# A change to a kernel

A Trainium2 kernel in raw Bass. Each change is traced through the code before it is run; then its result is given, and at the end why.

## The inputs

From the reference program:

~~~python
kernel_name = 'mk_gps_d1_gnn_r8_761aa2'
~~~

The reference program's inputs, by name, type and shape:

~~~text
x: float32 [1250, 512]
src: int32 [20000]
dst: int32 [20000]
L0_gnn_W_self: float32 [512, 512]
L0_gnn_W_neigh: float32 [512, 512]
L0_gnn_b: float32 [512]
L0_mix_Wq: float32 [512, 512]
L0_mix_bq: float32 [512]
L0_mix_Wk: float32 [512, 512]
L0_mix_bk: float32 [512]
L0_mix_Wv: float32 [512, 512]
L0_mix_bv: float32 [512]
L0_mix_Wo: float32 [512, 512]
L0_mix_bo: float32 [512]
L0_mix_bn_scale: float32 [512]
L0_mix_bn_bias: float32 [512]
L0_mix_bn_mean: float32 [512]
L0_mix_bn_var: float32 [512]
L0_ffn_Wq: float32 [512, 512]
L0_ffn_bq: float32 [512]
L0_ffn_Wk: float32 [512, 512]
L0_ffn_bk: float32 [512]
L0_ffn_Wv: float32 [512, 512]
L0_ffn_bv: float32 [512]
L0_ffn_Wo: float32 [512, 512]
L0_ffn_bo: float32 [512]
L0_ffn_g1: float32 [512]
L0_ffn_beta1: float32 [512]
L0_ffn_g2: float32 [512]
L0_ffn_beta2: float32 [512]
L0_ffn_Wg: float32 [512, 8]
L0_ffn_bg: float32 [8]
L0_ffn_W1: float32 [8, 512, 256]
L0_ffn_b1: float32 [8, 256]
L0_ffn_W2: float32 [8, 256, 512]
L0_ffn_b2: float32 [8, 512]
~~~

## The kernel

This version passes the check below. Parts that the changes do not touch are left out, as marked.

~~~python
import concourse.bass as bass
from concourse import mybir
from contextlib import ExitStack
F32 = mybir.dt.float32
F32R = mybir.dt.float32r
BF16 = mybir.dt.bfloat16
F16 = mybir.dt.float16
I32 = mybir.dt.int32
U32 = mybir.dt.uint32
ALU = mybir.AluOpType
ACT = mybir.ActivationFunctionType
AX = mybir.AxisListType
N, D, E = 1250, 512, 20000
P = 128
T = -(-N // P)
NP = T * P
KC = D // P
PIECES = [(0, 512), (512, 1024), (1024, NP)]
COUNT_PIECES = [(0, 512), (512, 1024), (1024, NP + 2)]
CE = 125
# ... lines 21 to 26 stand in the diff
BIG = 10000.0
def rows(t):
    return min(P, N - t * P)
def cols(t):
    return slice(t * P, t * P + rows(t))
def gps_layer(nc, x, src, dst, w_all, mix_bq, mix_bv, mix_rows, ffn_bq, ffn_bk, ffn_rows,
              wg, bg, b1, b2, out):
    ctx = ExitStack()
    with ctx:
# ... lines 36 to 38 left out
        def place(name, shape, dt, offset):
            return nc.alloc_sbuf_tensor_at(name, shape, dt, offset=offset)
        def region(size):
            o = at[0]
# ... lines 43 to 49 stand in the diff
                n *= s
# ... lines 51 to 57 stand in the diff
        rows_b = place("rows_b", [P, T, D], F32, r_b)
        mask = place("mask", [P, NE, NP], BF16, r_b)
        w_h = place("w_h", [P, 2, KC, D], F32R, r_w)
        w_l = place("w_l", [P, 2, KC, D], F32R, r_w + 16384)
        stage = place("stage", [P, KC, D], F32, r_stage)
        acc = place("acc", [P, T, D], F32, r_acc)
        prob = place("prob", [P, 2, NP], F32, r_p)
        adj_h = place("adj_h", [P, NP], F32R, r_p)
        adj_l = place("adj_l", [P, NP], F32R, r_p + 5120)
        tmp = place("tmp", [P, 2, NP], F32, r_p)
        row_c = place("row_c", [P, 6, D], F32, r_rows)
# ... lines 69 to 75 left out
        iota16 = place("iota16", [P, NP], F16, o); o += 2560
        bv_rep_h = place("bv_rep_h", [P, KC, P], F32R, o); o += 2048
        bv_rep_l = place("bv_rep_l", [P, KC, P], F32R, o); o += 2048
        edge_i = place("edge_i", [CP, 4, CE], I32, o)
# ... lines 80 to 88 stand in the diff
        ident = small("ident", [P, P], F32)
        ones = small("ones", [P, P], F32)
        zero16 = small("zero16", [P, D], BF16)
        edge_t = small("edge_t", [CE, 2, CH + 1], F32)
# ... lines 93 to 96 left out
        rs = small("rs", [P, T], F32)
        nr = small("nr", [P, T], F32)
        rdeg = small("rdeg", [P, T], F32)
        z_mix = small("z_mix", [P, T], F32)
# ... lines 101 to 109 stand in the diff
        tile_lo = small("tile_lo", [T, 2], F32)
        span = small("span", [T, 4], F32)
        span_i = small("span_i", [T, 2], I32)
        diag = place("diag", [CP, 4, CP], F32, r_w)
# ... lines 114 to 116 left out
        wg_h = place("wg_h", [P, KC, P], F32R, r_b + 20480)
        wg_l = place("wg_l", [P, KC, P], F32R, r_b + 22528)
        wg_f = place("wg_f", [P, KC, P], F32, r_b + 24576)
        lg_t = place("lg_t", [NE, NP], F32, r_b + 26624)
        oh_t = place("oh_t", [NE, NP], F32R, r_b + 31744)
        b2_f = place("b2_f", [NE, D], F32, r_over + 26048)
        sel = place("sel", [NE, NE, P], F32R, r_b + 36864)
        b2_h = place("b2_h", [NE, D], F32R, r_over + 24000)
        b2_l = place("b2_l", [NE, D], F32R, r_over + 20480)
        lg = place("lg", [P, T, NE], F32, r_over + 22528)
        m8 = place("m8", [P, T, 8], F32, r_over + 22848)
        ix = place("ix", [P, T, 8], U32, r_over + 23168)
# ... lines 129 to 140 stand in the diff
            return ctx.enter_context(nc.semaphore(name))
        filled = {s: sem("filled_" + s) for s in slot}
        drained = {s: sem("drained_" + s) for s in slot}
        jobs, used = {}, {s: 0 for s in slot}
        def book(key, s):
            jobs[key] = (s, used[s])
            used[s] += 1
# ... lines 148 to 169 left out
        for t in range(T):
            book(("o", t), "N%d" % (t % 2))
        for k in range(KC):
            book(("uT", k), "W%d" % (k % 2))
        for t in range(T):
# ... lines 175 to 186 stand in the diff
            book(("tkT", k), "W%d" % (k % 2))
        book("logits", "W0")
        book("lgrows", "N0")
        book("ohT", "W1")
        for e in range(NE):
            book(("mask", e), "W%d" % (e % 2))
        def wait_filled(eng, key):
            s, n = jobs[key]
            eng.wait_ge(filled[s], n + 1)
            return slot[s]
        def wait_drained(eng, key):
            s, n = jobs[key]
            eng.wait_ge(drained[s], n + 1)
# ... lines 200 to 202 left out
        s_stage, s_split, s_scaled = sem("weights_in"), sem("weights_split"), sem("q_weights_scaled")
        s_bq8 = sem("bq_scaled")
        s_setup = sem("setup")
        s_step = sem("vector_step")
        s_ef, s_dg, s_span = sem("edge_floats"), sem("diag_ready"), sem("span_ready")
        s_var, s_sqrt = sem("variance_ready"), sem("sqrt_ready")
        s_rows = sem("normalised_rows")
        s_hi = sem("hi_written")
        s_hot = [sem("onehots_ready%d" % i) for i in range(2)]
        s_hotfree = [sem("onehots_used%d" % i) for i in range(2)]
# ... lines 213 to 223 stand in the diff
        s_gelu, s_hm, s_hh, s_hl = sem("gelu"), sem("hidden_masked"), sem("hidden_hi"), sem("hidden_lo")
        s_hfill = [sem("h_filled%d" % i) for i in range(3)]
        s_y, s_yd, s_hused = sem("y_filled"), sem("y_drained"), sem("hidden_used")
# ... lines 227 to 234 stand in the diff
        STEPS = GROUPS * KC
        R_LN = 2 * KC * (GROUPS - 1) + 2
        HT = NP // 2
        PW = HT // 2
        block = ctx.enter_context(nc.Block())
        @block.sync
        def _(sp):
            sp.dma_start(edge_i[:, 0:2, :], src.rearrange("(j p e) -> p j e", j=2, p=CP)).then_inc(s_edge, 16)
            sp.dma_start(edge_i[:, 2:4, :], dst.rearrange("(j p e) -> p j e", j=2, p=CP)).then_inc(s_edge, 16)
# ... lines 244 to 249 left out
            def unit(u):
                if u:
                    sp.wait_ge(s_split, 2 * u)
                sp.dma_start(stage[:, :, :], w_all[u]).then_inc(s_stage, 16)
            unit(0)
            for i in range(6):
                sp.dma_start(row_c[:, i, :], mix_rows[i:i + 1, :].to_broadcast([P, D])).then_inc(s_rowc, 16)
            for u in range(1, W_Q):
                unit(u)
            sp.wait_ge(s_mixdone, T)
            for i in range(6):
# ... lines 261 to 290 stand in the diff
                sp.wait_ge(s_fin, t + 1)
                sp.dma_start(out[cols(t), :], tok[0:rows(t), t, :]).then_inc(s_out, 16)
            sp.wait_ge(s_out, 16 * T)
        @block.gpsimd
        def _(pool):
            pool.memset(ident[:, :], 0.0).then_inc(s_setup, 1)
            pool.memset(ones[:, :], 1.0).then_inc(s_setup, 1)
            pool.memset(hot_src[:, :, NP:NP + 2], 1.0).then_inc(s_setup, 1)
# ... lines 299 to 312 left out
            for u in range(n_units):
# ... lines 314 to 316 left out
                elif u - 2 in LAST_USE:
                    wait_filled(pool, LAST_USE[u - 2])
                elif u >= 2:
                    n = KC * ((u - 2 - UP) // 2 * 2 + 2)
                    if (u - UP) % 2:
                        pool.wait_ge(s_hused, n)
# ... lines 323 to 328 stand in the diff
                pool.tensor_copy(w_h[:, u % 2], stage[:, :, :]).then_inc(s_split, 1)
# ... lines 330 to 335 stand in the diff
                s, n = jobs[key]
                if n:
                    pe.wait_ge(drained[s], n)
                return slot[s]
            def end(ins, key):
                ins.then_inc(filled[jobs[key][0]], 1)
            def weights(u):
                pe.wait_ge(s_split, 2 * (u + 1))
                return w_h[:, u % 2], w_l[:, u % 2]
            def rows_product(out_ap, ah, al, sl, wh, wl, start=True, stop=True):
                steps = [(a, w, k) for k in range(KC) for a, w in ((ah, wh), (ah, wl), (al, wh))]
                for i, (a, w, k) in enumerate(steps):
                    last = pe.matmul(out_ap, a[:, k, sl], w[:, k, :], start=start and i == 0,
                                     stop=stop and i == len(steps) - 1)
                return last
            def feature_product(out_t, wh, wl, m, ah, al, pieces=PIECES):
                for c0, c1 in pieces:
                    steps = [(a, w, k) for k in range(KC) for a, w in ((ah, wh), (al, wh), (ah, wl))]
                    for i, (a, w, k) in enumerate(steps):
                        last = pe.matmul(out_t[:, c0:c1], w[:, k, m], a[:, k, c0:c1],
                                         start=i == 0, stop=i == len(steps) - 1)
                return last
            def transposes(tag, src_rows, ready):
                for k in range(KC):
                    o_ = begin((tag, k))
                    for t in range(T):
                        if k == 0:
                            ready(t)
                        last = pe.transpose(o_[:, cols(t)], src_rows[0:rows(t), t, k * P:(k + 1) * P],
                                            ident[0:rows(t), 0:rows(t)])
                    end(last, (tag, k))
            def chunk(m):
                return slice(m * P, (m + 1) * P)
# ... lines 369 to 441 left out
            for t in range(T):
                o_ = begin(("score", t))
                for c0, c1 in PIECES:
                    steps = [(a, b, k) for k in range(KC) for a, b in ((0, act_h), (0, act_l), (KC, act_h))]
                    for i, (a, b, k) in enumerate(steps):
                        last = pe.matmul(o_[0:rows(t), c0:c1], big[:, a + k, cols(t)], b[:, k, c0:c1],
                                         start=i == 0, stop=i == len(steps) - 1)
                end(last, ("score", t))
            vh, vl = weights(W_VT)
# ... lines 451 to 457 left out
            for t in range(T):
                last = pe.matmul(o_[0:rows(t), t:t + 1], col_acc[:, cols(t)], ones[:, 0:1], start=True, stop=True)
            end(last, "colsum")
            for m in range(KC):
                wait_drained(pe, ("foldN", m))
            for t in range(T):
                end(rows_product(begin(("o", t))[0:rows(t), :], act_h, act_l, cols(t), fold_h, fold_l), ("o", t))
            transposes("uT", rows_b, lambda t: pe.wait_ge(s_rows, T + t + 1))
            for k in range(KC):
                wait_drained(pe, ("uT", k))
            wh, wl = weights(W_V)
# ... lines 469 to 524 stand in the diff
                wait_drained(pe, ("tkT", k))
            pe.wait_ge(s_route, 2)
            end(feature_product(begin("logits"), wg_h, wg_l, slice(0, P), act_h, act_l), "logits")
            o_ = begin("lgrows")
            wait_drained(pe, "logits")
            for t in range(T):
# ... lines 531 to 542 stand in the diff
                    last = pe.matmul(o_[:, c0:c1], sel[:, e, :], oh_t[:, c0:c1], start=True, stop=True)
                end(last, ("mask", e))
            for s in slot:
                pe.wait_ge(drained[s], used[s])
            def up(n):
                g, j = divmod(n, KC)
                q, half = divmod(g, 2)
                wh, wl = weights(UP + 2 * q)
                for p in range(2):
# ... lines 552 to 554 left out
                    c0 = half * HT + p * PW
                    last = feature_product(hbank[r % 3], wh, wl, chunk(j), act_h[:, :, c0:c0 + PW],
                                           act_l[:, :, c0:c0 + PW], pieces=[(0, PW)])
                    last.then_inc(s_hfill[r % 3], 1)
            def down(n):
                g, j = divmod(n, KC)
                q, half = divmod(g, 2)
                wh, wl = weights(DOWN + 2 * q)
# ... lines 563 to 565 left out
                for i in range(T // 2):
# ... lines 567 to 572 left out
                    for k, (a, w) in enumerate(((hid_h, wh), (hid_h, wl), (hid_l, wh))):
                        last = pe.matmul(o_, a[:, n % 2, sl], w[:, j, :], start=g >= 2 and j == 0 and k == 0,
# ... lines 575 to 585 left out
        def _(act):
# ... lines 587 to 590 left out
                act.activation(rs[:, t0:t1], ve[:, t0:t1], ACT.Sqrt).then_inc(s_sqrt, 1)
            def hi(key, out_ap, in_of, bias=None):
                o_ = wait_filled(act, key)
                if bias is None:
# ... lines 595 to 600 stand in the diff
            for t in range(T):
                hi(("y", t), y_h[0:rows(t), t, :], lambda o_: o_[0:rows(t), :])
            for t in range(T):
                o_ = wait_filled(act, ("hist", t))
# ... lines 605 to 607 left out
                act.activation(counts[:, :], o_[:, 0:NP + 2], ACT.Copy).then_inc(drained["W0"], 1)
# ... lines 609 to 622 left out
            for t in range(T):
# ... lines 624 to 627 left out
                act.activation(prob[0:rows(t), t % 2, 0:N], slot[s][0:rows(t), 0:N], ACT.Exp,
                               bias=nmax[0:rows(t), t:t + 1], accum_out=z_mix[0:rows(t), t:t + 1]) \
                   .then_inc(s_exp, 1)
            for m in range(KC):
                if m == 0:
                    wait_filled(act, ("tT", KC - 1))
                hi(("foldN", m), fold_h[:, m, :], lambda o_: o_[:, :])
            sqrt_of_variance()
            for k in range(KC):
# ... lines 637 to 681 stand in the diff
                o_ = wait_filled(act, ("mask", e))
                act.activation(mask[:, e, :], o_[:, 0:NP], ACT.Copy).then_inc(drained[jobs[("mask", e)][0]], 1)
            hbank = [slot["W1"][:, 1024:1536], slot["N0"], slot["N1"]]
            for r in range(2 * STEPS + 1):
                if r < 2 * STEPS:
# ... lines 687 to 692 left out
                    act.activation(tmp[:, 0, (r % 2) * PW:(r % 2 + 1) * PW], hbank[r % 3][:, 0:PW], ACT.Gelu,
                                   bias=c_b1[:, ft:ft + 1]).then_inc(s_gelu, 1)
# ... lines 695 to 705 left out
        def _(dve):
            chain, his, sq = [0], [0], [0]
            def step(ins):
                ins.then_inc(s_step, 1)
                chain[0] += 1
                dve.wait_ge(s_step, chain[0])
            def lo(key, out_ap, in_of, hi_ap, bias=None):
                o_ = slot[jobs[key][0]]
                his[0] += 1
                dve.wait_ge(s_hi, his[0])
                if bias is None:
                    ins = dve.tensor_tensor(out_ap, in_of(o_), hi_ap.bitcast(F32), ALU.subtract)
                else:
                    ins = dve.scalar_tensor_tensor(out_ap, in_of(o_), bias, hi_ap.bitcast(F32), ALU.add,
                                                   ALU.subtract)
                ins.then_inc(drained[jobs[key][0]], 1)
# ... lines 722 to 858 left out
            def column_sums(t):
# ... lines 860 to 864 left out
                else:
                    ins = dve.scalar_tensor_tensor(col_acc[0:r, 0:N], prob[0:r, t % 2, 0:N], zt[0:r, t:t + 1],
# ... lines 867 to 906 left out
            for t in range(T):
                r = rows(t)
                normalise(rows_b[0:r, t, :], acc[0:r, t, :], t).then_inc(s_rows, 1)
# ... lines 910 to 972 stand in the diff
                step(normalise(own, acc[0:r, t, :], t))
                step(dve.tensor_tensor(own, own, row_c[0:r, 1, :], ALU.add))
                o_ = wait_filled(dve, ("sa", t))
                dve.tensor_tensor(tok[0:r, t, :], o_[0:r, :], own, ALU.add).then_inc(drained[jobs[("sa", t)][0]], 1)
                wait_drained(dve, ("sa", t))
            for t in range(T):
                moments(t, tok[0:rows(t), t, :])
            finish_moments()
# ... lines 981 to 996 stand in the diff
            step(dve.tensor_copy(lg[:, 0:T - 1, :], o_[:, 0:(T - 1) * NE].rearrange("p (t e) -> p t e", e=NE)))
            dve.tensor_copy(lg[0:last_r, T - 1, :], o_[0:last_r, (T - 1) * NE:T * NE]).then_inc(drained["N0"], 1)
            wait_drained(dve, "lgrows")
            for t in range(T):
                r = rows(t)
                step(dve.max(m8[0:r, t, :], lg[0:r, t, :]))
                step(dve.max_index(ix[0:r, t, :], m8[0:r, t, :], lg[0:r, t, :]))
                step(dve.tensor_copy(ixf[0:r, t:t + 1], ix[0:r, t, 0:1]))
                dve.tensor_scalar(oh[0:r, t, :], iota8[0:r, :], ixf[0:r, t:t + 1], None, ALU.is_equal).then_inc(s_route, 1)
# ... lines 1006 to 1017 stand in the diff
                t = half * (T // 2) + i
                r = rows(t)
                dve.tensor_tensor(tok[0:r, t, :], ybank[i][0:r, :], tok[0:r, t, :], ALU.add).then_inc(s_yd, 1)
            def finish_rows(t):
                r = rows(t)
                scaled_norm(tok, t, row_c[0:r, 4, :], acc[0:r, t, :]).then_inc(s_fin, 1)
            ybank = [slot["W0"][:, 0:512], slot["W0"][:, 512:1024], slot["W0"][:, 1024:1536],
                     slot["W1"][:, 0:512], slot["W1"][:, 512:1024]]
            for r in range(2 * STEPS + 1):
                if r < 2 * STEPS:
# ... lines 1028 to 1030 left out
                    c0 = half * HT + (r % 2) * PW
# ... lines 1032 to 1106 left out
~~~

## The check

Each version is built for the chip and then run in the instruction-level simulator with its race detector on. The run must end, and the outputs must be finite and agree with the reference within bounds. A version can fail by a data race, a semaphore race, a deadlock, NaN or inf, wrong values, a read of memory that it has not written, or a refusal by the build. The simulator fills memory that was never written with NaN and refuses most reads of bytes that still belong to an earlier tile.

## Change 1, to the kernel above

~~~diff
--- before.py
+++ after.py
@@ -21,6 +21,7 @@
 CH = E // CE
 CP = CH // 2
 NH, DH = 8, 64
+ZR = 32
 NE, HID = 8, 256
 UNITS = NH * T
 LN_EPS = 1e-5
@@ -43,7 +44,7 @@
             at[0] += -(-size // 32) * 32
             return o
         r_act, r_b, r_w, r_stage = region(40960), region(40960), region(32768), region(8192)
-        r_acc, r_p, r_rows, r_over = region(20480), region(10240), region(12288), region(40960)
+        r_acc, r_rows, r_p, r_over = region(20480), region(12288), region(10240), region(40960)
         def small(name, shape, dt):
             n = 1
             for s in shape[1:]:
@@ -51,7 +52,7 @@
             return place(name, shape, dt, region(n * mybir.dt.size(dt)))
         act_h = place("act_h", [P, KC, NP], F32R, r_act)
         act_l = place("act_l", [P, KC, NP], F32R, r_act + 20480)
-        ctx_rows = place("ctx_rows", [P, T, D], F32, r_act)
+        context_f = place("context_f", [P, KC, NP], F32, r_act + 20480)
         big = place("big", [P, 2 * KC, NP], F32R, r_b)
         y_h = place("y_h", [P, T, D], F32R, r_b)
         y_l = place("y_l", [P, T, D], F32R, r_b + 20480)
@@ -80,9 +81,17 @@
         edge_f = place("edge_f", [CP, 4, CE], F32, o + 2016); o += 4032
         work1 = place("work1", [P, D], F32, o); o += 2048
         assert o <= r_over + 40960
-        val = place("val", [P, T, NH, 3 * DH], BF16, r_over)
-        pt_h = place("pt_h", [P, 2, T, P], F16, r_over + 30720)
-        pt_l = place("pt_l", [P, 2, T, P], F16, r_over + 35840)
+        val_h = place("val_h", [P, T, NH, DH + ZR], F32R, r_p)
+        val_l = place("val_l", [P, T, NH, DH], F32R, r_p + 30720)
+        val_f = place("val_f", [P, T, NH, DH], F32, r_p + 30720)
+        stack_x = place("stack_x", [P, 4, NP], F32R, r_acc)
+        pr = place("pr", [P, 2, NP], F32, r_w)
+        pr_l = place("pr_l", [P, 2, NP], F32R, r_w)
+        pr_h = place("pr_h", [P, 2, NP], F32R, r_w + 10240)
+        piece_max = place("piece_max", [P, T, 3], F32, r_w + 20480)
+        neg_max = place("neg_max", [P, P], F32, r_w + 20608)
+        max_parts = place("max_parts", [P, P], F32, r_w + 21120)
+        tile_mask = place("tile_mask", [P, T], F32, r_w + 21632)
         tok = place("tok", [P, T, D], F32, r_over)
         hid_h = place("hid_h", [P, 2, 640], F32R, r_over + 30720)
         hid_l = place("hid_l", [P, 2, 640], F32R, r_over + 35840)
@@ -101,9 +110,6 @@
         nmax = small("nmax", [P, T], F32)
         cfac = small("cfac", [P, T], F32)
         zt = small("zt", [P, T], F32)
-        nm = small("nm", [P, 2], F32)
-        zz = small("zz", [P, 2], F32)
-        rz = small("rz", [P, 2], F32)
         cols_c = small("cols_c", [P, 4 * KC + 16 + 1], F32)
         bq_pair = small("bq_pair", [P, KC, 2], F32R)
         bt = small("bt", [P, KC], F32)
@@ -129,12 +135,12 @@
         ixf = place("ixf", [P, T], F32, r_over + 23488)
         oh = place("oh", [P, T, NE], F32, r_over + 23552)
         iota8 = small("iota8", [P, NE], F32)
-        cten = place("cten", [P, DH], F32, region(256))
         assert at[0] <= nc.sbuf_usable_end, (at[0], nc.sbuf_usable_end)
         c_mbq, c_mbv = cols_c[:, 0:KC], cols_c[:, KC:2 * KC]
         c_fbq, c_fbk = cols_c[:, 2 * KC:3 * KC], cols_c[:, 3 * KC:4 * KC]
         c_b1, c_bg = cols_c[:, 4 * KC:4 * KC + 16], cols_c[0:NE, 4 * KC + 16:4 * KC + 17]
         qk_dram = nc.dram_tensor("qk_dram", [2, NH, 2, DH, NP], F32, kind="Internal").ap()
+        x1_dram = nc.dram_tensor("x1_dram", [N, D], F32, kind="Internal").ap()
         slot = {s: ctx.enter_context(nc.psum_tensor(s, [P, 512 * n], F32))[:, :]
                 for s, n in (("W0", 3), ("W1", 3), ("N0", 1), ("N1", 1))}
         def sem(name):
@@ -175,12 +181,26 @@
             book(("v", t), "N%d" % (t % 2))
         for i in range(2 * KC):
             book(("qk", i), "W%d" % (i % 2))
+        pieces_no = [0]
+        def book_narrow(key):
+            book(key, "N%d" % (pieces_no[0] % 2))
+            pieces_no[0] += 1
+        def max_tiles(i):
+            h, t = divmod(i, T)
+            return [(h + 1, a) for a in ([0, 1] if t == 0 else [t + 1] if t < T - 1 else []) if h + 1 < NH]
+        def book_maxima(h, t):
+            for c in range(len(PIECES)):
+                book_narrow(("max", h, t, c))
+            if t == T - 1:
+                book_narrow(("turn", h))
+        for t in range(T):
+            book_maxima(0, t)
         for i in range(UNITS):
-            book(("S", i), "W0")
-            book(("PT", i), "W1")
-            book(("AV", i), "N%d" % (i % 2))
-        for k in range(KC):
-            book(("cT", k), "W%d" % (k % 2))
+            book(("ST", i), "W0")
+            for h, t in max_tiles(i):
+                book_maxima(h, t)
+        for h in range(NH):
+            book(("AV", h), "W1")
         for t in range(T):
             book(("sa", t), "N%d" % (t % 2))
         for k in range(KC):
@@ -213,11 +233,14 @@
         s_deg = sem("degrees_read")
         s_max, s_exp, s_pfree = sem("mix_max"), sem("mix_exp"), sem("mix_prob_used")
         s_bqp, s_bvr = sem("bq_pair_ready"), sem("bv_rep_ready")
-        s_v32, s_v1, s_v2r, s_v2, s_v3 = (sem("v_sum"), sem("v_part1"), sem("v_rest"), sem("v_part2"),
-                                          sem("v_part3"))
+        s_vh, s_vl, s_vpad = sem("v_hi"), sem("v_lo"), sem("v_blocks")
         s_store = [sem("qk_store%d" % i) for i in range(4)]
-        s_stack = [sem("stack_in%d" % i) for i in range(2)]
-        s_amax, s_aexp, s_aptr = sem("att_max"), sem("att_exp"), sem("att_prob_hi")
+        s_stack = [sem("stack_in%d" % i) for i in range(3)]
+        s_amax = sem("maxima_found")
+        s_clear, s_shift, s_ppad = sem("stack_cleared"), sem("maxima_in_stack"), sem("prob_pads")
+        s_phi, s_plo, s_av = sem("prob_hi"), sem("prob_lo"), sem("prob_used")
+        s_ctx, s_chi, s_clo = sem("context_ready"), sem("context_hi"), sem("context_lo")
+        s_spill, s_x1 = sem("x1_stored"), sem("x1_back")
         s_pads, s_mixdone = sem("pads_zeroed"), sem("mix_rows_done")
         s_tok, s_route = sem("tokens_ready"), sem("router_step")
         s_wg, s_b2 = sem("router_weights_in"), sem("b2_in")
@@ -227,8 +250,14 @@
         s_fin, s_out = sem("row_final"), sem("out_stored")
         W_NEIGH, W_SELF, W_QT, W_KT, W_VT, W_MO, W_V, W_Q, W_K, W_O = range(10)
         LAST_USE = {W_NEIGH: ("y", T - 1), W_SELF: ("self", T - 1), W_QT: ("foldM", KC - 1), W_KT: "bt",
-                    W_VT: ("foldN", KC - 1), W_MO: "bvo", W_V: ("v", T - 1), W_Q: ("qk", KC - 1),
-                    W_K: ("qk", 2 * KC - 1), W_O: ("sa", T - 1)}
+                    W_VT: ("foldN", KC - 1), W_MO: "bvo", W_V: ("v", T - 1),
+                    W_O: ("sa", T - 1)}
+        QK = [(0, 0), (0, 1), (1, 0), (1, 1), (0, 2), (0, 3), (1, 2), (1, 3)]
+        LAST_USE[W_Q], LAST_USE[W_K] = ("qk", 5), ("qk", 7)
+        Q1, Q2, K1, K2 = range(4)
+        def stack(h):
+            b = (h + 2) % 3
+            return stack_x if b == 2 else big[:, 4 * b:4 * b + 4, :]
         UP, DOWN = 10, 11
         GROUPS = NE // 2 * 2
         n_units = UP + NE
@@ -261,30 +290,42 @@
                 sp.dma_start(row_c[:, i, :], ffn_rows[i:i + 1, :].to_broadcast([P, D])).then_inc(s_ffnrow, 16)
             for u in (W_Q, W_K):
                 unit(u)
-            for i in range(2 * KC):
+            for t in range(T):
+                sp.dma_start(x1_dram[cols(t), :], acc[0:rows(t), t, :]).then_inc(s_spill, 16)
+            def load_stack(h):
+                b, st = (h + 2) % 3, stack(h)
+                sp.dma_start(st[:, Q1, :].bitcast(F32), qk_dram[0, h].rearrange("a d n -> (a d) n")).then_inc(s_stack[b], 16)
+                for dst_, which, part in ((st[0:DH, Q2, :], 0, 0), (st[0:DH, K1, :], 1, 0),
+                                          (st[DH:P, K1, :], 1, 0), (st[0:DH, K2, :], 1, 1)):
+                    sp.dma_start(dst_.bitcast(F32), qk_dram[which, h, part]).then_inc(s_stack[b], 16)
+            for i, (which, k) in enumerate(QK):
                 wait_drained(sp, ("qk", i))
                 for part in range(2):
                     for hh in range(2):
-                        sp.dma_start(qk_dram[i // KC, 2 * (i % KC) + hh, part],
+                        sp.dma_start(qk_dram[which, 2 * k + hh, part],
                                      big[hh * DH:(hh + 1) * DH, part * KC + i % KC, :].bitcast(F32)) \
                           .then_inc(s_store[i % 4], 16)
+                if i == 3:
+                    sp.wait_ge(s_store[0], 64)
+                    sp.wait_ge(s_store[2], 64)
+                    sp.wait_ge(s_spill, 16 * T)
+                    sp.wait_ge(s_rows, 2 * T)
+                    load_stack(0)
             for i in range(4):
                 sp.wait_ge(s_store[i], 2 * 64)
-            for h in range(NH):
-                if h >= 2:
-                    wait_filled(sp, ("S", (h - 1) * T - 1))
-                b = 3 * (h % 2)
-                sp.dma_start(big[:, b, :].bitcast(F32), qk_dram[0, h].rearrange("a d n -> (a d) n")).then_inc(s_stack[h % 2], 16)
-                for part in range(2):
-                    for rep in range(2):
-                        sp.dma_start(big[rep * DH:(rep + 1) * DH, b + 1 + part, :].bitcast(F32), qk_dram[1, h, part]) \
-                          .then_inc(s_stack[h % 2], 16)
             unit(W_O)
+            for h in range(1, NH):
+                if h >= 3:
+                    wait_filled(sp, ("ST", (h - 2) * T - 1))
+                load_stack(h)
+            wait_filled(sp, ("ST", 7 * T - 1))
+            for t in range(T):
+                sp.dma_start(acc[0:rows(t), t, :], x1_dram[cols(t), :]).then_inc(s_x1, 16)
+            sp.wait_ge(s_pads, 1)
+            sp.dma_start(wg_f[:, :, 0:NE], wg).then_inc(s_wg, 16)
+            wait_filled(sp, ("AV", NH - 1))
+            sp.dma_start(b2_f[:, :], b2).then_inc(s_b2, 16)
             unit(UP)
-            wait_filled(sp, ("sa", T - 1))
-            sp.wait_ge(s_pads, 3)
-            sp.dma_start(wg_f[:, :, 0:NE], wg).then_inc(s_wg, 16)
-            sp.dma_start(b2_f[:, :], b2).then_inc(s_b2, 16)
             for u in range(DOWN, n_units):
                 unit(u)
             for t in range(T):
@@ -323,6 +364,8 @@
                     else:
                         r = 2 * n - 1
                         pool.wait_ge(s_hfill[r % 3], r // 3 + 1)
+                if u in (W_O, UP):
+                    wait_filled(pool, ("AV", NH - 1))
                 if u == W_Q:
                     pool.tensor_scalar(stage[:, :, :], stage[:, :, :], DH ** -0.5, None, ALU.mult).then_inc(s_scaled, 1)
                     pool.wait_ge(s_scaled, 1)
@@ -330,6 +373,20 @@
                 pool.wait_ge(s_split, 2 * u + 1)
                 pool.tensor_tensor(w_l[:, u % 2], stage[:, :, :], w_h[:, u % 2].bitcast(F32), ALU.subtract) \
                     .then_inc(s_split, 1)
+                if u == W_K:
+                    pool.wait_ge(s_split, 2 * (u + 1))
+                    for h in range(NH):
+                        if h == 0:
+                            pool.wait_ge(s_spill, 16 * T)
+                            pool.wait_ge(s_rows, 2 * T)
+                        elif h < 3:
+                            for i in range(4):
+                                pool.wait_ge(s_store[i], 2 * 64)
+                        else:
+                            wait_filled(pool, ("ST", (h - 2) * T - 1))
+                        for c, (a, v) in enumerate(((Q2, 0.0), (K2, 1.0))):
+                            pool.memset(stack(h)[DH:P, a, :].bitcast(F32), v).then_inc(s_clear, 1)
+                            pool.wait_ge(s_clear, 2 * h + c + 1)
         @block.tensor
         def _(pe):
             def begin(key):
@@ -469,56 +526,69 @@
             for t in range(T):
                 end(rows_product(begin(("v", t))[0:rows(t), :], act_h, act_l, cols(t), wh, wl), ("v", t))
             for i in range(2 * KC):
-                wh, wl = weights(W_Q + i // KC)
-                end(feature_product(begin(("qk", i)), wh, wl, chunk(i % KC), act_h, act_l), ("qk", i))
-            def scores(i):
+                which, k = QK[i]
+                wh, wl = weights(W_Q + which)
+                end(feature_product(begin(("qk", i)), wh, wl, chunk(k), act_h, act_l), ("qk", i))
+            def maxima(h, t):
+                st = stack(h)
+                if t == 0:
+                    pe.wait_ge(s_stack[(h + 2) % 3], 80 * (h // 3 + 1))
+                    pe.wait_ge(s_clear, 2 * h + 2)
+                for c, (c0, c1) in enumerate(PIECES):
+                    o_ = begin(("max", h, t, c))
+                    pe.matmul(o_[0:rows(t), 0:c1 - c0], st[:, Q1, cols(t)], st[:, K1, c0:c1], start=True, stop=False)
+                    end(pe.matmul(o_[0:rows(t), 0:c1 - c0], st[:, Q2, cols(t)], st[:, K2, c0:c1], start=False,
+                                  stop=True), ("max", h, t, c))
+                if t == T - 1:
+                    o_ = begin(("turn", h))
+                    pe.wait_ge(s_amax, h + 1)
+                    end(pe.transpose(o_[:, 0:P], neg_max[:, :], ident[:, :]), ("turn", h))
+            def shifted_scores(i):
                 h, t = divmod(i, T)
+                st = stack(h)
                 if t == 0:
-                    pe.wait_ge(s_stack[h % 2], 80 * (h // 2 + 1))
-                o_ = begin(("S", i))
-                b = 3 * (h % 2)
+                    pe.wait_ge(s_shift, h + 1)
+                o_ = begin(("ST", i))
                 for c0, c1 in PIECES:
-                    for part in range(2):
-                        last = pe.matmul(o_[0:rows(t), c0:c1], big[:, b, cols(t)], big[:, b + 1 + part, c0:c1],
-                                         start=part == 0, stop=part == 1)
-                end(last, ("S", i))
-            def turn(i):
-                t = i % T
-                pe.wait_ge(s_aexp, i + 1)
-                o_ = begin(("PT", i))
-                for kt in range(T):
-                    last = pe.transpose(o_[:, kt * P:kt * P + rows(t)], prob[0:rows(t), i % 2, chunk(kt)],
-                                        ident[0:rows(t), 0:rows(t)])
-                end(last, ("PT", i))
+                    pe.matmul(o_[0:rows(t), c0:c1], st[:, K1, cols(t)], st[:, Q1, c0:c1], start=True, stop=False)
+                    last = pe.matmul(o_[0:rows(t), c0:c1], st[:, K2, cols(t)], st[:, Q2, c0:c1], start=False, stop=True)
+                end(last, ("ST", i))
             def values(i):
                 h, t = divmod(i, T)
-                wait_drained(pe, ("PT", i))
+                r = rows(t)
+                if t == 0:
+                    begin(("AV", h))
                 if i == 0:
-                    pe.wait_ge(s_v3, T)
-                o_ = begin(("AV", i))
-                for kt in range(T):
-                    r = rows(kt)
-                    pe.matmul(o_[0:rows(t), 0:3 * DH], pt_h[0:r, i % 2, kt, 0:rows(t)], val[0:r, kt, h, :],
-                              start=kt == 0, stop=False, skip_group_check=True)
-                    last = pe.matmul(o_[0:rows(t), 0:2 * DH], pt_l[0:r, i % 2, kt, 0:rows(t)],
-                                     val[0:r, kt, h, 0:2 * DH], start=False, stop=kt == T - 1,
-                                     skip_group_check=True)
-                end(last, ("AV", i))
-            for i in range(UNITS + 2):
+                    pe.wait_ge(s_vl, T)
+                    pe.wait_ge(s_vpad, 1)
+                    pe.wait_ge(s_ppad, 2)
+                o_ = slot["W1"]
+                pe.wait_ge(s_phi, i + 1)
+                for a, b in ((val_h, pr_h), (val_l, pr_h), (val_h, pr_l)):
+                    if b is pr_l:
+                        pe.wait_ge(s_plo, i + 1)
+                    for c0, c1 in PIECES:
+                        last = pe.matmul(o_[0:DH if a is val_l else DH + ZR, c0:c1], a[0:r, t, h, :],
+                                         b[0:r, i % 2, c0:c1],
+                                         start=t == 0 and a is val_h and b is pr_h,
+                                         stop=t == T - 1 and b is pr_l)
+                if t == T - 1:
+                    end(last, ("AV", h))
+                else:
+                    last.then_inc(s_av, 1)
+            for t in range(T):
+                maxima(0, t)
+            for i in range(UNITS + 1):
                 if i < UNITS:
-                    scores(i)
-                if i >= 2:
-                    values(i - 2)
-                if 1 <= i <= UNITS:
-                    turn(i - 1)
-            wait_drained(pe, ("AV", UNITS - 2))
-            wait_drained(pe, ("AV", UNITS - 1))
-            transposes("cT", ctx_rows, lambda t: None)
-            for k in range(KC):
-                wait_drained(pe, ("cT", k))
+                    shifted_scores(i)
+                    for h, t in max_tiles(i):
+                        maxima(h, t)
+                if i:
+                    values(i - 1)
+            pe.wait_ge(s_clo, NH)
             wh, wl = weights(W_O)
             for t in range(T):
-                end(rows_product(begin(("sa", t))[0:rows(t), :], big[:, 0:KC], big[:, KC:2 * KC], cols(t), wh, wl),
+                end(rows_product(begin(("sa", t))[0:rows(t), :], act_h, act_l, cols(t), wh, wl),
                     ("sa", t))
             transposes("tkT", tok, lambda t: pe.wait_ge(s_tok, t + 1))
             for k in range(KC):
@@ -531,12 +601,11 @@
                 last = pe.transpose(o_[0:rows(t), t * NE:(t + 1) * NE], lg_t[:, cols(t)], ident[0:NE, 0:NE])
             end(last, "lgrows")
             o_ = begin("ohT")
-            pe.wait_ge(s_route, 2 + T)
+            pe.wait_ge(s_route, 4 + NE + T)
             for t in range(T):
                 last = pe.transpose(o_[0:NE, cols(t)], oh[0:rows(t), t, :], ident[0:rows(t), 0:rows(t)])
             end(last, "ohT")
             wait_drained(pe, "ohT")
-            pe.wait_ge(s_route, 2 + T + NE + 2)
             for e in range(NE):
                 o_ = begin(("mask", e))
                 for c0, c1 in PIECES:
@@ -595,6 +664,11 @@
                     act.activation(out_ap, in_of(o_), ACT.Copy).then_inc(s_hi, 1)
                 else:
                     act.activation(out_ap, in_of(o_), ACT.Identity, bias=bias).then_inc(s_hi, 1)
+            def context_hi(h):
+                p0 = h % 2 * DH
+                act.wait_ge(s_ctx, h + 1)
+                act.activation(act_h[p0:p0 + DH, h // 2, 0:N], context_f[p0:p0 + DH, h // 2, 0:N], ACT.Copy) \
+                   .then_inc(s_chi, 1)
             sqrt_of_variance()
             for k in range(KC):
                 hi(("xT", k), act_h[:, k, 0:N], lambda o_: o_[:, 0:N])
@@ -637,45 +711,34 @@
                 hi(("uT", k), act_h[:, k, 0:N], lambda o_: o_[:, 0:N])
             for t in range(T):
                 r = rows(t)
-                v = tmp[0:r, t % 2, 0:D].rearrange("p (h d) -> p h d", h=NH)
-                act.wait_ge(s_v32, t + 1)
-                act.activation(val[0:r, t, :, 0:DH], v, ACT.Copy).then_inc(s_v1, 1)
-                act.wait_ge(s_v2r, t + 1)
-                act.activation(val[0:r, t, :, DH:2 * DH], v, ACT.Copy).then_inc(s_v2, 1)
-            for i in range(2 * KC):
-                c = cols_c[:, 2 * KC + i:2 * KC + i + 1]
+                wait_drained(act, ("v", t))
+                if t == 0:
+                    wait_filled(act, ("o", T - 1))
+                act.activation(val_h[0:r, t, :, 0:DH], val_f[0:r, t, :, :], ACT.Copy) \
+                   .then_inc(s_vh, 1)
+            for i, (which, k) in enumerate(QK):
+                c = cols_c[:, 2 * KC + which * KC + k:2 * KC + which * KC + k + 1]
                 if i >= 4:
                     act.wait_ge(s_store[i % 4], 64)
                 if i == 0:
-                    wait_drained(act, ("uT", KC - 1))
                     act.wait_ge(s_bq8, 1)
                 hi(("qk", i), big[:, i % KC, :], lambda o_: o_[:, 0:NP], bias=c)
-            for i in range(UNITS + 1):
-                if i < UNITS:
-                    r = rows(i % T)
-                    act.wait_ge(s_amax, i + 1)
-                    if i == 0:
-                        act.wait_ge(s_pads, 1)
-                    if i >= 2:
-                        wait_filled(act, ("PT", i - 2))
-                        wait_drained(act, ("AV", i - 2))
-                    act.activation(prob[0:r, i % 2, 0:N], slot["W0"][0:r, 0:N], ACT.Exp,
-                                   bias=nm[0:r, i % 2:i % 2 + 1], accum_out=zz[0:r, i % 2:i % 2 + 1]) \
-                       .then_inc(s_aexp, 1)
-                if i:
-                    j = i - 1
-                    r = rows(j % T)
-                    o_ = wait_filled(act, ("PT", j))
-                    if j >= 2:
-                        wait_filled(act, ("AV", j - 2))
-                    act.activation(pt_h[:, j % 2, :, 0:r],
-                                   o_[:, 0:NP].rearrange("p (a b) -> p a b", b=P)[:, :, 0:r], ACT.Copy) \
-                       .then_inc(s_aptr, 1)
-            wait_filled(act, ("S", UNITS - 1))
-            for k in range(KC):
-                hi(("cT", k), big[:, k, 0:N], lambda o_: o_[:, 0:N])
+            for i in range(UNITS):
+                h, t = divmod(i, T)
+                r = rows(t)
+                o_ = wait_filled(act, ("ST", i))
+                if i >= 2:
+                    if (i - 2) % T == T - 1:
+                        wait_filled(act, ("AV", (i - 2) // T))
+                    else:
+                        act.wait_ge(s_av, i - 1 - (i - 1) // T)
+                act.activation(pr[0:r, i % 2, 0:N], o_[0:r, 0:N], ACT.Exp).then_inc(drained["W0"], 1)
+                wait_drained(act, ("ST", i))
+                act.activation(pr_h[0:r, i % 2, 0:N], pr[0:r, i % 2, 0:N], ACT.Copy).then_inc(s_phi, 1)
+                if t == 2 and h:
+                    context_hi(h - 1)
+            context_hi(NH - 1)
             sqrt_of_variance()
-            act.wait_ge(s_pads, 2)
             for k in range(KC):
                 hi(("tkT", k), act_h[:, k, 0:N], lambda o_: o_[:, 0:N])
             for e in range(NE):
@@ -910,63 +973,101 @@
             for k in range(KC):
                 lo(("uT", k), act_l[:, k, 0:N], lambda o_: o_[:, 0:N], act_h[:, k, 0:N])
             dve.wait_ge(s_ffnrow, 96)
-            for t in range(T):
-                r = rows(t)
-                v = tmp[0:r, t % 2, 0:D]
-                vh = v.rearrange("p (h d) -> p h d", h=NH)
+            dve.memset(val_h[:, :, :, DH:DH + ZR].bitcast(F32), 1.0).then_inc(s_vpad, 1)
+            def value_lo(t):
+                dve.wait_ge(s_vh, t + 1)
+                dve.tensor_tensor(val_l[0:rows(t), t, :, :], val_f[0:rows(t), t, :, :], val_h[0:rows(t), t, :, 0:DH].bitcast(F32), ALU.subtract) \
+                   .then_inc(s_vl, 1)
+            for t in range(T):
+                r = rows(t)
                 o_ = wait_filled(dve, ("v", t))
-                if t >= 2:
-                    dve.wait_ge(s_v3, t - 1)
-                dve.tensor_tensor(v, o_[0:r, :], row_c[0:r, 0, :], ALU.add).then_inc(drained[jobs[("v", t)][0]], 1)
-                wait_drained(dve, ("v", t))
-                dve.engine_nop().then_inc(s_v32, 1)
-                dve.wait_ge(s_v1, t + 1)
-                dve.tensor_tensor(vh, vh, val[0:r, t, :, 0:DH], ALU.subtract).then_inc(s_v2r, 1)
-                dve.wait_ge(s_v2r, t + 1)
-                dve.wait_ge(s_v2, t + 1)
-                dve.tensor_tensor(val[0:r, t, :, 2 * DH:3 * DH], vh, val[0:r, t, :, DH:2 * DH], ALU.subtract) \
-                   .then_inc(s_v3, 1)
-            for i in range(2 * KC):
+                dve.tensor_tensor(val_f[0:r, t, :, :], o_[0:r, :].rearrange("p (h d) -> p h d", h=NH),
+                                  row_c[0:r, 0, :].rearrange("p (h d) -> p h d", h=NH), ALU.add) \
+                   .then_inc(drained[jobs[("v", t)][0]], 1)
+                if t:
+                    value_lo(t - 1)
+            value_lo(T - 1)
+            for i, (which, k) in enumerate(QK):
                 if i >= 4:
                     dve.wait_ge(s_store[i % 4], 64)
-                lo(("qk", i), big[:, KC + i % KC, :], lambda o_: o_[:, 0:NP], big[:, i % KC, :],
-                   bias=cols_c[:, 2 * KC + i:2 * KC + i + 1])
-            dve.wait_ge(s_v3, T)
-            dve.memset(prob[:, :, N:NP], 0.0).then_inc(s_pads, 1)
-            for i in range(UNITS + 2):
-                if i < UNITS:
-                    r = rows(i % T)
-                    o_ = wait_filled(dve, ("S", i))
-                    if i >= 2:
-                        dve.wait_ge(s_aexp, i - 1)
-                    dve.tensor_reduce(nm[0:r, i % 2:i % 2 + 1], o_[0:r, 0:N], AX.X, ALU.max, negate=True) \
+                c = 2 * KC + which * KC + k
+                lo(("qk", i), big[:, KC + i % KC, :], lambda o_: o_[:, 0:NP], big[:, i % KC, :], bias=cols_c[:, c:c + 1])
+            dve.memset(pr_l[:, :, N:NP].bitcast(F32), 0.0).then_inc(s_ppad, 1)
+            dve.memset(pr_h[:, :, N:NP].bitcast(F32), 0.0).then_inc(s_ppad, 1)
+            step(dve.memset(piece_max[:, :, :], 0.0))
+            step(dve.memset(neg_max[:, :], 0.0))
+            step(dve.tensor_tensor(tile_mask[:, :], ident[:, DH:DH + T], ident[:, 96:96 + T], ALU.add))
+            def maxima(h, t):
+                r = rows(t)
+                for c, (c0, c1) in enumerate(PIECES):
+                    o_ = wait_filled(dve, ("max", h, t, c))
+                    dve.tensor_reduce(piece_max[0:r, t, c:c + 1], o_[0:r, 0:min(c1, N) - c0], AX.X, ALU.max) \
+                       .then_inc(drained[jobs[("max", h, t, c)][0]], 1)
+                if t == T - 1:
+                    for c in range(2):
+                        wait_drained(dve, ("max", h, t, 1 + c))
+                    if h:
+                        dve.wait_ge(s_shift, h)
+                    step(dve.tensor_reduce(neg_max[:, DH:DH + T], piece_max[:, :, :], AX.X, ALU.max, negate=True))
+                    dve.tensor_reduce(neg_max[:, 96:96 + T], piece_max[:, :, :], AX.X, ALU.max, negate=True) \
                        .then_inc(s_amax, 1)
-                if i >= 2:
-                    j = i - 2
-                    h, t = divmod(j, T)
-                    r = rows(t)
-                    o_ = wait_filled(dve, ("AV", j))
-                    dve.wait_ge(s_aexp, j + 1)
-                    step(dve.reciprocal(rz[0:r, 0:1], zz[0:r, j % 2:j % 2 + 1]))
-                    step(dve.tensor_reduce(cten[0:r, :], o_[0:r, 0:3 * DH].rearrange("p (g d) -> p d g", g=3), AX.X,
-                                           ALU.add))
-                    dve.tensor_scalar(ctx_rows[0:r, t, h * DH:(h + 1) * DH], cten[0:r, :], rz[0:r, 0:1], None,
-                                      ALU.mult).then_inc(drained[jobs[("AV", j)][0]], 1)
-                    wait_drained(dve, ("AV", j))
-                if i < UNITS:
-                    dve.wait_ge(s_aexp, i + 1)
-                    dve.wait_ge(s_amax, i + 1)
-                    dve.engine_nop().then_inc(drained["W0"], 1)
-                if 1 <= i <= UNITS:
-                    j = i - 1
-                    r = rows(j % T)
-                    o_ = wait_filled(dve, ("PT", j))
-                    dve.wait_ge(s_aptr, j + 1)
-                    dve.tensor_tensor(pt_l[:, j % 2, :, 0:r],
-                                      o_[:, 0:NP].rearrange("p (a b) -> p a b", b=P)[:, :, 0:r],
-                                      pt_h[:, j % 2, :, 0:r], ALU.subtract).then_inc(drained["W1"], 1)
-            for k in range(KC):
-                lo(("cT", k), big[:, KC + k, 0:N], lambda o_: o_[:, 0:N], big[:, k, 0:N])
+            def shift(h):
+                o_ = wait_filled(dve, ("turn", h))
+                parts = max_parts[DH:P, :]
+                step(dve.tensor_copy(parts.bitcast(F32R), o_[DH:P, 0:P]))
+                dve.tensor_tensor(max_parts[96:P, :], o_[96:P, 0:P], max_parts[96:P, :], ALU.subtract) \
+                   .then_inc(drained[jobs[("turn", h)][0]], 1)
+                wait_drained(dve, ("turn", h))
+                dve.tensor_tensor(stack(h)[DH:P, Q2, :].rearrange("p (t q) -> p t q", t=T),
+                                  parts.unsqueeze(1).to_broadcast([DH, T, P]),
+                                  tile_mask[DH:P, :].unsqueeze(2).to_broadcast([DH, T, P]), ALU.mult) \
+                   .then_inc(s_shift, 1)
+            def context(h):
+                p0 = h % 2 * DH
+                o_ = wait_filled(dve, ("AV", h))
+                c_ = context_f[p0:p0 + DH, h // 2, 0:N]
+                for p1 in (p0, p0 + ZR):
+                    step(dve.reciprocal(context_f[p1:p1 + ZR, h // 2, 0:N], o_[DH:DH + ZR, 0:N]))
+                dve.tensor_tensor(c_, o_[0:DH, 0:N], c_, ALU.mult).then_inc(drained["W1"], 1)
+                wait_drained(dve, ("AV", h))
+                dve.engine_nop().then_inc(s_ctx, 1)
+            def context_lo(h):
+                p0 = h % 2 * DH
+                dve.wait_ge(s_chi, h + 1)
+                dve.tensor_tensor(act_l[p0:p0 + DH, h // 2, 0:N], context_f[p0:p0 + DH, h // 2, 0:N],
+                                  act_h[p0:p0 + DH, h // 2, 0:N].bitcast(F32), ALU.subtract) \
+                   .then_inc(s_clo, 1)
+            for t in range(T):
+                maxima(0, t)
+            shift(0)
+            for i in range(UNITS):
+                h, t = divmod(i, T)
+                r = rows(t)
+                for a, b in max_tiles(i):
+                    maxima(a, b)
+                if t == 0 and h:
+                    context(h - 1)
+                dve.wait_ge(s_phi, i + 1)
+                dve.tensor_tensor(pr_l[0:r, i % 2, 0:N], pr[0:r, i % 2, 0:N], pr_h[0:r, i % 2, 0:N].bitcast(F32),
+                                  ALU.subtract).then_inc(s_plo, 1)
+                if t == T - 2 and h + 1 < NH:
+                    shift(h + 1)
+                if t == 3 and h:
+                    context_lo(h - 1)
+            dve.memset(wg_f[:, :, :], 0.0).then_inc(s_pads, 1)
+            context(NH - 1)
+            context_lo(NH - 1)
+            dve.wait_ge(s_wg, 16)
+            dve.tensor_copy(wg_h[:, :, :], wg_f[:, :, :]).then_inc(s_route, 1)
+            dve.wait_ge(s_route, 1)
+            dve.tensor_tensor(wg_l[:, :, :], wg_f[:, :, :], wg_h[:, :, :].bitcast(F32), ALU.subtract).then_inc(s_route, 1)
+            dve.wait_ge(s_b2, 16)
+            dve.tensor_copy(b2_h[:, :], b2_f[:, :]).then_inc(s_route, 1)
+            dve.wait_ge(s_route, 3)
+            dve.tensor_tensor(b2_l[:, :], b2_f[:, :], b2_h[:, :].bitcast(F32), ALU.subtract).then_inc(s_route, 1)
+            for e in range(NE):
+                dve.tensor_scalar(sel[:, e, :], ones[0:NE, :], ident[0:NE, e:e + 1], None, ALU.mult).then_inc(s_route, 1)
+            dve.wait_ge(s_x1, 16 * T)
             for t in range(T):
                 r = rows(t)
                 own = tmp[0:r, 0, 0:D]
@@ -981,16 +1082,8 @@
             for t in range(T):
                 r = rows(t)
                 scaled_norm(tok, t, row_c[0:r, 2, :], row_c[0:r, 3, :]).then_inc(s_tok, 1)
-            wait_filled(dve, ("cT", KC - 1))
-            dve.memset(act_h[:, :, N:NP].bitcast(F32), 0.0).then_inc(s_pads, 1)
-            wait_filled(dve, ("sa", T - 1))
-            dve.memset(wg_f[:, :, :], 0.0).then_inc(s_pads, 1)
             for k in range(KC):
                 lo(("tkT", k), act_l[:, k, 0:N], lambda o_: o_[:, 0:N], act_h[:, k, 0:N])
-            dve.wait_ge(s_wg, 16)
-            dve.tensor_copy(wg_h[:, :, :], wg_f[:, :, :]).then_inc(s_route, 1)
-            dve.wait_ge(s_route, 1)
-            dve.tensor_tensor(wg_l[:, :, :], wg_f[:, :, :], wg_h[:, :, :].bitcast(F32), ALU.subtract).then_inc(s_route, 1)
             o_ = wait_filled(dve, "logits")
             dve.tensor_scalar(lg_t[:, :], o_[0:NE, 0:NP], c_bg, None, ALU.add).then_inc(drained["W0"], 1)
             o_ = wait_filled(dve, "lgrows")
@@ -1006,12 +1099,6 @@
             step(dve.memset(oh_t[:, N:NP].bitcast(F32), 0.0))
             o_ = wait_filled(dve, "ohT")
             dve.tensor_copy(oh_t[:, 0:N], o_[0:NE, 0:N]).then_inc(drained["W1"], 1)
-            for e in range(NE):
-                dve.tensor_scalar(sel[:, e, :], ones[0:NE, :], ident[0:NE, e:e + 1], None, ALU.mult).then_inc(s_route, 1)
-            dve.wait_ge(s_b2, 16)
-            dve.tensor_copy(b2_h[:, :], b2_f[:, :]).then_inc(s_route, 1)
-            dve.wait_ge(s_route, 2 + T + NE + 1)
-            dve.tensor_tensor(b2_l[:, :], b2_f[:, :], b2_h[:, :].bitcast(F32), ALU.subtract).then_inc(s_route, 1)
             for s in ("W0", "W1"):
                 dve.wait_ge(drained[s], used[s])
             def fold_in(i, half):
~~~

### Trace

1. Hunks in order.
 - Constants: `ZR = 32`.
 - Regions: `r_rows` and `r_p` swap.
 - Placements: `context_f` aliases `act_l`. `val_h` starts at `r_p`, `val_l` and `val_f` at `r_p + 30720`. `stack_x` is `acc`. `pr*`, `neg_max`, `max_parts` and the mask lie in the weights region.
 - Small tiles and `cten` go; `x1_dram` arrives.
 - Bookings: narrow `max`/`turn` on N0/N1, `ST` on W0, `AV` per head on W1.
 - Semaphores, `QK` order and `stack(h)`.
 - SP: spill, five-part stack loads, reload.
 - Pool: stack memsets and an AV wait for W_O and UP.
 - PE, ACT and DVE: attention with transposed scores. Router preparation moves earlier.

2. Bytes. `val_h` is 10*8*96*4 = 30720, covering `r_p` (10240) and `r_over`+0..20480. `val_l` is 20480, ending at `r_over`+40960. This needs `r_p` directly before `r_over`, and the swap gives that. `stack_x` is 4*1280*4 = 20480, equal to `acc`. `pr` takes `r_w`+0..10240, `pr_h` up to 20480, `piece_max` 120 bytes at 20480, `neg_max` 20608..21120, `max_parts` to 21632, then the mask. All lie inside 32768. Small space shrinks.

3. Is `acc` lost? SP stores it to `x1_dram` after `s_mixdone` and waits `s_spill` 160 and `s_rows` 2T before `load_stack(0)`. Pool waits for the same two before its first memset. The reload follows `("ST", 7*T-1)`, the last read of head 6, the last head with b=2 (heads 0, 3, 6). DVE waits `s_x1` 160. The final write of `acc` and the place of `s_mixdone` are in left-out lines. The printed second `normalise` only reads `acc`.

4. QK stores. Unit i writes `big[i%KC]` and `big[KC+i%KC]`; for i=4 both ACT and DVE wait `s_store[0]` 64, and store 4 waits for its drain, so 64 means exactly store 0. Head 0 needs (0,0) at i=0 and (1,0) at i=2, hence `s_store[0]` and `s_store[2]` at 64 after i=3. Heads 1 and 2 overwrite `big` only after all four counts reach 128, on both SP and Pool. The bias column 2*KC+which*KC+k matches the chunk.

5. Removed `wait_drained(act, ("uT", KC-1))`: can ACT overwrite `rows_b` too early? `hi(("qk",0))` waits for a product that PE issues after its own waits on all uT drains. Closed.

6. Stack contents. Q1 = (Qh, Ql), K1 = (Kh, Kh), Q2 low half = Qh, K2 low half = Kl, upper halves 0 and 1. The sum is QhKh+QlKh+QhKl. Five DMAs give 80: head 0 b=2 waits 80, head 3 waits 160, head 7 b=0 waits 240. Reuse for head 3 waits `("ST", 9)`, head 0's last reader. The `s_clear` value 2h+2 matches two memsets per head.

7. Shift. `neg_max` columns 64+t and 96+t transpose to rows 64+t and 96+t. The copy rounds both, and the subtraction leaves the residue in 96 onward. `tile_mask` is ident[:,64+t]+ident[:,96+t], selecting exactly these two rows, and K2's ones add them. Unused columns were zeroed by the memset, and the last tile's rows 98..127 have zero maxima. PE's `turn` wait is h+1, with one `s_amax` per head. DVE rewrites `neg_max` after `s_shift` h. Two SBUF inputs of the product both start at partition 64.

8. `maxima` at t=9 waits only pieces 1 and 2. Pieces alternate N0/N1, so piece 0 shares piece 2's slot and its count is implied. Head 0 uses 30 pieces plus one turn; the parity comes from the same counter PE follows. PE order (all head 0, then ST i, then maxima) is the booking order.

9. Deadlock around i=8 to 10. At i=8 both sides run maxima(1,9). PE's turn needs `s_amax` 2, which DVE gives after those reductions without needing values(7). `shift(1)` comes at DVE i=8, after `s_phi` 9; ACT for that needs ST 8 and `s_av` 7, from values(6) already issued. At i=10 PE runs ST(10), maxima(2,0), (2,1), values(9), ending AV 0. DVE runs those maxima, then `context(0)`. values(10) begins AV 1 after that drain. ACT `context_hi(0)` is at i=12 and `context_lo(0)` at DVE i=13. No cycle.

10. Probability buffers. ACT waits `i - 1 - (i - 1) // T` on `s_av`: i=2 gives 1; i=12 gives 10, values 0..10 minus value 9. For i=11 the AV branch is taken. For i=79 it is 78-7 = 71, right for values 0..77. `pr_l` is pr in place; DVE subtracts after `s_phi`, so ACT has finished reading. Pads N..NP are memset and covered by `s_ppad` 2. The first writes over W_K's weights follow qk 7's fill.

11. AV product. `val_h` gives 96 output rows, `val_l` 64 within the same quadrants. The first matmul per bank uses start, and later ones add where bits are set, as the Trainium skill's PSUM page describes. `skip_group_check` is absent, but every group is opened and closed by a full 96-row matmul. Rows 64..95 all hold the denominator, since `val_h`'s pads are 1.0. Pad times `pr_l` adds the low part. The reciprocals go to p0 and p0+32, covering 64 partitions. The multiply then reads one PSUM input and one SBUF input.

12. Does `val_*` overwrite something live? DVE's memset follows lo of uT, and PE issued every "o" before uT. The Trainium skill states that matmuls complete in program order. `value_lo(t)` waits `s_vh`, after ACT's read of `val_f`; PE waits `s_vl` T and `s_vpad`.

13. `context_f`/`act_l`: qk reads ended long before. Only columns 0..N are written, so the old zero pads of `act_h` survive, and the removed pad memset was needed only by `ctx_rows`. PE waits `s_clo` 8. The tkT overwrites wait for fills that follow sa.

14. Router preparation. `wg_*` and `sel` lie in the second half of `r_b`, last used by head 5. Head 7 uses the first half. `b2_f` loads after AV 7. `b2_l` 20480..22528, `lg` 22528, `oh` to 23872, `b2_h` 24000..26048: none overlap, and `tok` ends at 20480. `s_route`: 2+2+8, then T, equals `4 + NE + T`. `work1`'s offset and the helper scratch are in left-out lines; nothing printed shows a clash.

15. Weights: W_O and UP splits wait AV 7, protecting `pr`. SP's `unit(W_O)` needs `s_split` 18, given before Pool's memsets, so no cycle arises.

16. Forecast: the riskiest new access is the stack overlay on `acc`, closed by `s_spill`, `s_rows` and `("ST", 7*T-1)`. Remaining doubt lies in unseen helpers and the group check of step 11. No fault was found, so a pass is expected.

Verdict before the run: it passes the check (chance of passing: 77 in 100).

### Result

The version passed the check.

## Why change 1 passed

A near version read memory that it had not written, or went out of bounds:

~~~text
RuntimeError: Attempt to read data for sbuf tensor pr_l_83 (id: 41) accessed memory that's potentially conflicting with
  - pr_82 (line 41, 
~~~

From that version to this one:

~~~diff
--- before.py
+++ after.py
@@ -319,5 +319,5 @@
                     wait_filled(sp, ("ST", (h - 2) * T - 1))
                 load_stack(h)
-            wait_filled(sp, ("ST", 6 * T - 1))
+            wait_filled(sp, ("ST", 7 * T - 1))
             for t in range(T):
                 sp.dma_start(acc[0:rows(t), t, :], x1_dram[cols(t), :]).then_inc(s_x1, 16)
@@ -993,5 +993,5 @@
                 c = 2 * KC + which * KC + k
                 lo(("qk", i), big[:, KC + i % KC, :], lambda o_: o_[:, 0:NP], big[:, i % KC, :], bias=cols_c[:, c:c + 1])
-            dve.memset(pr[:, :, N:NP], 0.0).then_inc(s_ppad, 1)
+            dve.memset(pr_l[:, :, N:NP].bitcast(F32), 0.0).then_inc(s_ppad, 1)
             dve.memset(pr_h[:, :, N:NP].bitcast(F32), 0.0).then_inc(s_ppad, 1)
             step(dve.memset(piece_max[:, :, :], 0.0))
~~~

The easiest place to break is the padding of the in-place pair. `pr` and `pr_l` are both placed at `r_w`. ACT writes `pr` on columns `0:N`, and DVE writes `pr_l` on `0:N`. PE, however, reads `b[0:r, i % 2, c0:c1]`, whose last piece runs to `NP`, that is columns 1250 to 1279. Only a memset supplies those columns.

In the passing version it is `dve.memset(pr_l[:, :, N:NP].bitcast(F32), 0.0)`, under the name PE reads. PE waits `s_ppad` 2 before the first product. `pr_h` has its own memset, and nothing printed reads the pads of `pr`.

The near version wrote the same bytes with `pr[:, :, N:NP]`. Its message says a read of `pr_l` touched memory potentially conflicting with `pr`. The only printed read of `pr_l` is PE's third product, `(val_h, pr_l)`. The other differing line, SP's wait before the reload of `acc`, touches neither `pr` nor `pr_l`. With `6 * T - 1` it would let the reload write `stack_x` while head 6 still reads it, a separate fault that this message does not report. The deciding rule comes from the message and the stated check: most reads, this matmul's among them, are refused while their bytes still belong to another tile. On a chip those bytes would hold the same zeros in order, so that refusal looks like the checker's alone (not run). The columns `0:N` change owner safely, because DVE's subtraction rewrites them as `pr_l` before `s_plo` lets PE read.

The trace in hindsight. The forecast was right. 

Step 10 held the decisive place, but closed it with "Pads N..NP are memset and covered by `s_ppad` 2". That settles order and value, and omits under which name the shared bytes are written, which is the difference that the message concerns. The other difference, the reload's wait, is the one that step 3 checked. The recounts hold: `s_av` 10 at i=12 and 71 at i=79, `s_route` 12 before the one-hots, and stack counts 80, 160 and 240.

The result settles step 11's doubt for the build and simulator: the products are accepted without `skip_group_check`. Steps 3 and 14 rested partly on left-out lines for `s_mixdone`, the last writes of `acc`, and helper scratch; step 13 on the earlier zeroing of the act pads. This run shows no fault there.

To carry over. When two names share bytes for an in-place update, check that padding columns outside the update are written under the name the later reader uses, as well as with the right value and order.
